# A change to a kernel

A Trainium2 kernel in raw Bass. Each change is traced through the code before it is run; then its result is given, and at the end why.

## The inputs

The reference program's inputs, by name, type and shape:

~~~text
x: float32 [32, 128, 128]
cond_1024: float32 [32, 128]
fside_Bx1x1024x16_0: float32 [32, 1, 128, 16]
itok_B_14_1018: int32 [32]
L0_cond_W_f: float32 [128, 128]
L0_cond_b_f: float32 [128]
L0_cond_W_i: float32 [128, 128]
L0_cond_b_i: float32 [128]
L0_cond_W_h: float32 [128, 128]
L0_cond_b_h: float32 [128]
L1_cond_W_router: float32 [8, 256]
L1_cond_router_bias: float32 [8]
L1_cond_s_w1: float32 [2, 256, 128]
L1_cond_s_w3: float32 [2, 256, 128]
L1_cond_s_w2: float32 [2, 128, 256]
L1_cond_r_w1: float32 [8, 128, 128]
L1_cond_r_w2: float32 [8, 128, 128]
L2_cond_W: float32 [128, 128]
L2_cond_fc_bias: float32 [128]
~~~

## The kernel

This version passes the check below.

~~~python
import concourse.bass as bass
from concourse import mybir
from contextlib import ExitStack
B, S, D = 32, 128, 128
R = 16
E = 8
SHARED = 2
GB = 4
N = GB * S
GROUPS = B // GB
PAD = S + 1
EPS = 1e-8
KEEP = 0.8
BIG = 3.0e38
SU = SHARED * 2
NH = 6
HALF = N // 2
WF, WI, WH = 0, 1, 2
W1, W3, WR = 0, SU, 2 * SU
UPS = 2 * SU + E
X_CHUNKS = ((0, 1), (1, 2), (2, 3), (3, GROUPS))
TILE = 32
COND, BIASES, ROUTER = 0, B, B + 4
ROUTE_BIAS = ROUTER + 2 * TILE
INDEX = ROUTE_BIAS + E
RANK = INDEX + 2
SMALL = RANK + E
GATE_STEPS = 23
SETUP_STEPS = 8
def build(nc, xT, small_in, vT, uD, itok, gatesT, s1T, s3T, s2T, r1T, r2T, wlT, outT):
    F32, F32R, I32 = mybir.dt.float32, mybir.dt.float32r, mybir.dt.int32
    ALU, ACT, AX = mybir.AluOpType, mybir.ActivationFunctionType, mybir.AxisListType
    gate_dram = nc.dram_tensor("gate_dram", [GROUPS, TILE, N], F32, kind="Internal").ap()
    with ExitStack() as ctx:
        def sb(name, shape, dt=F32):
            return ctx.enter_context(nc.sbuf_tensor(name, shape, dt))
        def sem(name):
            return ctx.enter_context(nc.semaphore(name))
        w_gate = sb("w_gate", [128, 3, 128])
        w_raw = sb("w_raw", [128, UPS, 128])
        w_hi = sb("w_hi", [128, UPS, 128], F32R)
        w_lo = sb("w_lo", [128, UPS, 128], F32R)
        w_down = sb("w_down", [128, SU + E, 128])
        w_lin = sb("w_lin", [128, 2 * S])
        small = sb("small", [128, SMALL])
        router = small[:, ROUTER:ROUTER + 2 * TILE].rearrange("p (h e) -> p h e", h=2)
        cond = small[:, COND:COND + B]
        biases = small[:, BIASES:BIASES + 4]
        route_bias = small[:, ROUTE_BIAS:ROUTE_BIAS + E]
        rank = small[:, RANK:RANK + E]
        index = small[:, INDEX:INDEX + 2]
        eps_col = sb("eps_col", [128, 1])
        ones = sb("ones", [128, 128])
        scan_mask = sb("scan_mask", [128, GB * PAD])
        tok_i = sb("tok_i", [128, B], I32)
        tok_f = sb("tok_f", [128, B])
        keep = sb("keep", [128, B])
        all_zero = sb("all_zero", [128, B])
        hit_a = sb("hit_a", [128, B])
        hit_b = sb("hit_b", [128, B])
        gain = sb("gain", [128, B])
        bias2 = sb("bias2", [128, B])
        route_cond = sb("route_cond", [128, GROUPS])
        x_all = sb("x_all", [128, B * S])
        forget = sb("forget", [128, N])
        inp = sb("inp", [128, N])
        gate_sum = sb("gate_sum", [128, N])
        log_sum = sb("log_sum", [128, N])
        inv_sum = sb("inv_sum", [128, N])
        forget_norm = sb("forget_norm", [128, N])
        inp_cand = sb("inp_cand", [128, N])
        new_info = sb("new_info", [128, N])
        log_ret = sb("log_ret", [128, GB * PAD])
        log_cum = sb("log_cum", [128, GB * PAD])
        scaling = sb("scaling", [128, N])
        retained = sb("retained", [128, N])
        rate = sb("rate", [128, GB * PAD])
        carry = sb("carry", [128, GB * PAD])
        pad_one = sb("pad_one", [128, GB * PAD])
        suffix = sb("suffix", [128, GB * PAD])
        decay = sb("decay", [128, GB * PAD])
        x_decay = sb("x_decay", [128, N])
        scaled = sb("scaled", [128, GB * PAD])
        scaled_cum = sb("scaled_cum", [128, GB * PAD])
        hidden = sb("hidden", [128, N])
        x1 = [sb(f"x1_{p}", [128, N]) for p in range(2)]
        x1_hi = [sb(f"x1_hi{p}", [128, N], F32R) for p in range(2)]
        x1_lo = [sb(f"x1_lo{p}", [128, N], F32R) for p in range(2)]
        score_rows = sb("score_rows", [128, S])
        score = sb("score", [128, S])
        t8 = {n: sb(n, [128, GB, E]) for n in
              ("biased", "top1", "ranked1", "one1", "rest", "top2", "ranked2", "one2", "chosen", "kept", "even",
               "gate_a")}
        t1 = {n: sb(n, [128, GB]) for n in
              ("max1", "first1", "max2", "first2", "denom", "denom_eps", "inv_denom", "valid", "gain_valid",
               "fallback")}
        gate_cols = sb("gate_cols", [128, S])
        gate_T = sb("gate_T", [128, S])
        gates = [sb(f"gates{p}", [128, E * N]) for p in range(2)]
        silu = [sb(f"silu{p}", [128, N]) for p in range(2)]
        h_shared = sb("h_shared", [128, SU, N])
        h_gated = [sb(f"h_gated{p}", [128, N]) for p in range(NH)]
        x2 = sb("x2", [128, N])
        v_in = [sb(f"v_in{p}", [GB * R, 128]) for p in range(2)]
        u_in = [sb(f"u_in{p}", [GB * R, N]) for p in range(2)]
        w_eff = [sb(f"w_eff{p}", [128, N]) for p in range(2)]
        x3 = sb("x3", [128, N])
        x2_gain = sb("x2_gain", [128, N])
        out_sb = sb("out_sb", [128, N])
        two_banks = ctx.enter_context(nc.psum_tensor("two_banks", [128, 2, N], F32))
        bank = [two_banks[:, 0, :]] + [ctx.enter_context(nc.psum_tensor(f"bank{i}", [128, N], F32)) for i in range(1, 7)]
        ACC, ROUTE, LINEAR = bank[5], bank[6], two_banks[:, 1, :]
        ROWS, PAIR = 2 * R, 2 * S
        PAIRS = ((bank[1], bank[2]), (bank[3], bank[4]), (bank[0], bank[1]), (bank[2], bank[3]))
        GATE_BANKS = (bank[4], bank[0], bank[1])
        UP = (bank[2], bank[3], bank[4], bank[0], bank[1], bank[2], bank[3], bank[4])
        LAST = (LINEAR, bank[6], bank[0], bank[1])
        wg_loaded, small_loaded, consts_loaded = sem("wg_loaded"), sem("small_loaded"), sem("consts_loaded")
        tok_loaded = sem("tok_loaded")
        s1_loaded, s3_loaded, r1_loaded = sem("s1_loaded"), sem("s3_loaded"), sem("r1_loaded")
        down_loaded = sem("down_loaded")
        x_loaded = [sem(f"x{c}_loaded") for c in range(len(X_CHUNKS))]
        v_loaded = [sem(f"v_loaded{p}") for p in range(2)]
        u_loaded = [sem(f"u_loaded{p}") for p in range(2)]
        gate_stored = sem("gate_stored")
        gates_loaded = [[sem(f"gates_loaded{p}{q}") for q in range(E // 2)] for p in range(2)]
        out_stored = sem("out_stored")
        pool_ready, pads_ready, padding_ready = sem("pool_ready"), sem("pads_ready"), sem("padding_ready")
        keep_ready, kept_counted = sem("keep_ready"), sem("kept_counted")
        setup_step, cond_routed, route_cond_ready = sem("setup_step"), sem("cond_routed"), sem("route_cond_ready")
        shared_split, routed_split = sem("shared_split"), sem("routed_split")
        gates_mm = sem("gates_mm")
        forget_ready, inp_ready, inp_cand_ready = sem("forget_ready"), sem("inp_ready"), sem("inp_cand_ready")
        gate_sum_ready, log_sum_ready, inv_sum_ready = sem("gate_sum_ready"), sem("log_sum_ready"), sem("inv_sum_ready")
        forget_norm_ready, new_info_ready = sem("forget_norm_ready"), sem("new_info_ready")
        rate_ready, carry_ready, suffix_ready = sem("rate_ready"), sem("carry_ready"), sem("suffix_ready")
        decay_ready, x_decay_ready = sem("decay_ready"), sem("x_decay_ready")
        log_ret_ready, log_cum_ready = sem("log_ret_ready"), sem("log_cum_ready")
        scaling_ready, retained_ready = sem("scaling_ready"), sem("retained_ready")
        scaled_ready, scaled_cum_ready, hidden_ready = sem("scaled_ready"), sem("scaled_cum_ready"), sem("hidden_ready")
        x1_ready, x1_hi_ready, x1_lo_ready = sem("x1_ready"), sem("x1_hi_ready"), sem("x1_lo_ready")
        route_mm, score_rows_ready, score_ready = sem("route_mm"), sem("score_rows_ready"), sem("score_ready")
        gate_step, gates_T_ready = sem("gate_step"), sem("gates_T_ready")
        shared_mm, silu_ready, h_shared_ready = sem("shared_mm"), sem("silu_ready"), sem("h_shared_ready")
        expert_mm, gelu_ready, h_gated_ready, down_mm = sem("expert_mm"), sem("gelu_ready"), sem("h_gated_ready"), sem("down_mm")
        x2_ready = sem("x2_ready")
        lowrank_mm, w_eff_ready, linear_mm = sem("lowrank_mm"), sem("w_eff_ready"), sem("linear_mm")
        act2_ready, x3_ready, out_ready = sem("act2_ready"), sem("x3_ready"), sem("out_ready")
        last_x2_ready, last_linear_mm, last_act2_ready = sem("last_x2_ready"), sem("last_linear_mm"), sem("last_act2_ready")
        x2_gain_ready, last_out_ready = sem("x2_gain_ready"), sem("last_out_ready")
        block = ctx.enter_context(nc.Block())
        def cols(g):
            return slice(g * N, (g + 1) * N)
        def seq(t):
            return t[:].rearrange("p (b s) -> p b s", b=GB)
        def backwards(t):
            return t[:, ::-1]
        @block.sync
        def _(sp):
            def load_x(c):
                a, b = X_CHUNKS[c]
                sp.dma_start(x_all[:, a * N:b * N], xT[:, a * N:b * N]).then_inc(x_loaded[c], 16)
            def load_lowrank(g):
                if g >= 2:
                    sp.wait_ge(lowrank_mm, 2 * g - 2)
                sp.dma_start(v_in[g % 2][:], vT[:, g * D:(g + 1) * D]).then_inc(v_loaded[g % 2], 16)
                sp.dma_start(u_in[g % 2][:], uD[:, cols(g)]).then_inc(u_loaded[g % 2], 16)
            def spread_gates(g):
                sp.wait_ge(gates_T_ready, g + 1)
                sp.dma_start(gate_dram[g].rearrange("c (b t) -> b c t", b=GB), gate_T[:]).then_inc(gate_stored, 16)
                sp.wait_ge(gate_stored, 16 * (g + 1))
                if g >= 2:
                    sp.wait_ge(h_gated_ready, E * (g - 1))
                for q in range(E // 2):
                    pair = gate_dram[g, 2 * q:2 * q + 2].rearrange("e t -> (e t)")
                    sp.dma_start(gates[g % 2][:, 2 * q * N:2 * (q + 1) * N],
                                 pair.partition_broadcast(128)).then_inc(gates_loaded[g % 2][q], 16)
            def store(g):
                sp.wait_ge(out_ready, g + 1)
                sp.dma_start(outT[:, cols(g)], out_sb[:]).then_inc(out_stored, 16)
            load_x(0)
            load_x(1)
            sp.dma_start(w_raw[:, W1:W3, :], s1T).then_inc(s1_loaded, 16)
            sp.dma_start(w_raw[:, W3:WR, :], s3T).then_inc(s3_loaded, 16)
            load_lowrank(0)
            sp.dma_start(w_lin[:], wlT).then_inc(consts_loaded, 16)
            sp.dma_start(w_raw[:, WR:UPS, :], r1T).then_inc(r1_loaded, 16)
            sp.dma_start(w_down[:, 0:SU], s2T).then_inc(down_loaded, 16)
            sp.dma_start(w_down[:, SU:], r2T).then_inc(down_loaded, 16)
            load_x(2)
            load_lowrank(1)
            load_x(3)
            spread_gates(0)
            load_lowrank(2)
            spread_gates(1)
            for g in range(2, GROUPS):
                store(g - 2)
                if g + 1 < GROUPS:
                    load_lowrank(g + 1)
                spread_gates(g)
            store(GROUPS - 2)
            for h in range(2):
                sp.wait_ge(last_out_ready, h + 1)
                start = (GROUPS - 1) * N + h * HALF
                sp.dma_start(outT[:, start:start + HALF], x3[:, h * HALF:(h + 1) * HALF]).then_inc(out_stored, 16)
            sp.wait_ge(out_stored, 16 * (GROUPS + 1))
        @block.scalar
        def _(act):
            def load_table(name):
                nc.scalar.preload_act_table_set(name)
            def sigmoids(g):
                act.wait_ge(gates_mm, 3 * g + 1)
                if g >= 1:
                    act.wait_ge(forget_norm_ready, g)
                nc.scalar.activation(forget[:], GATE_BANKS[0][:], ACT.Sigmoid, bias=biases[:, 0:1])\
                    .then_inc(forget_ready, 1)
                act.wait_ge(gates_mm, 3 * g + 2)
                if g >= 1:
                    act.wait_ge(inp_cand_ready, g)
                nc.scalar.activation(inp[:], GATE_BANKS[1][:], ACT.Sigmoid, bias=biases[:, 1:2]).then_inc(inp_ready, 1)
            def inverses(g):
                act.wait_ge(gate_sum_ready, g + 1)
                nc.scalar.activation(log_sum[:], gate_sum[:], ACT.Ln, bias=eps_col[:, 0:1]).then_inc(log_sum_ready, 1)
                act.wait_ge(log_sum_ready, g + 1)
                if g >= 1:
                    act.wait_ge(new_info_ready, g)
                nc.scalar.activation(inv_sum[:], log_sum[:], ACT.Exp, scale=-1.0).then_inc(inv_sum_ready, 1)
            def first_retentions():
                act.wait_ge(forget_norm_ready, 1)
                nc.scalar.activation(seq(log_ret)[:, :, 1:PAD], seq(forget_norm), ACT.Ln, bias=eps_col[:, 0:1])\
                    .then_inc(log_ret_ready, 1)
            def first_scalings():
                act.wait_ge(log_cum_ready, 1)
                for j in range(GB):
                    last = nc.scalar.activation(scaling[:, j * S:(j + 1) * S], log_cum[:, j * PAD:j * PAD + S], ACT.Exp,
                                                scale=-1.0, bias=log_cum[:, j * PAD + S:(j + 1) * PAD])
                last.then_inc(scaling_ready, 1)
                nc.scalar.activation(seq(retained), seq(log_cum)[:, :, 1:PAD], ACT.Exp).then_inc(retained_ready, 1)
            def scores(g):
                act.wait_ge(route_mm, g + 1)
                if g == 0:
                    act.wait_ge(route_cond_ready, 1)
                else:
                    act.wait_ge(score_ready, g)
                nc.scalar.activation(score_rows[:], ROUTE[:, 0:S], ACT.Sigmoid, bias=route_cond[:, g:g + 1])\
                    .then_inc(score_rows_ready, 1)
            def split_x1(g):
                act.wait_ge(x1_ready, g + 1)
                nc.scalar.activation(x1_hi[g % 2][:], x1[g % 2][:], ACT.Copy).then_inc(x1_hi_ready, 1)
            def silus(g):
                for s in range(SU):
                    k = SU * g + s
                    act.wait_ge(shared_mm, k + 1)
                    if k >= 2:
                        act.wait_ge(h_shared_ready, k - 1)
                    nc.scalar.activation(silu[s % 2][:], PAIRS[s][0][:], ACT.Silu).then_inc(silu_ready, 1)
                    if s == 1 and g >= 2:
                        output(g - 2)
            def gelu(g, e):
                act.wait_ge(expert_mm, E * g + e + 1)
                nc.scalar.activation(UP[e][:], UP[e][:], ACT.Gelu).then_inc(gelu_ready, 1)
            def linear(g):
                act.wait_ge(linear_mm, g + 1)
                if g == 0:
                    act.wait_ge(setup_step, SETUP_STEPS)
                for j in range(GB):
                    last = nc.scalar.activation(LINEAR[:, j * S:(j + 1) * S], LINEAR[:, j * S:(j + 1) * S], ACT.Gelu,
                                                bias=bias2[:, GB * g + j:GB * g + j + 1])
                last.then_inc(act2_ready, 1)
            def output(g):
                act.wait_ge(x3_ready, g + 1)
                if g >= 1:
                    act.wait_ge(out_stored, 16 * g)
                for j in range(GB):
                    last = nc.scalar.activation(out_sb[:, j * S:(j + 1) * S], x3[:, j * S:(j + 1) * S], ACT.Copy,
                                                scale=gain[:, GB * g + j:GB * g + j + 1])
                last.then_inc(out_ready, 1)
            load_table("sigmoid_and_others")
            act.dma_start(w_gate[:], gatesT).then_inc(wg_loaded, 16)
            act.dma_start(small[:], small_in).then_inc(small_loaded, 16)
            act.dma_start(tok_i[:], itok.partition_broadcast(128)).then_inc(tok_loaded, 16)
            act.wait_ge(small_loaded, 16)
            act.wait_ge(pads_ready, 4)
            sigmoids(0)
            load_table("natural_log_exp_and_others")
            inverses(0)
            first_retentions()
            act.wait_ge(s1_loaded, 16)
            act.wait_ge(s3_loaded, 16)
            nc.scalar.activation(w_hi[:, W1:WR, :], w_raw[:, W1:WR, :], ACT.Copy).then_inc(shared_split, 1)
            first_scalings()
            load_table("sigmoid_and_others")
            sigmoids(1)
            scores(0)
            for g in range(GROUPS):
                nxt = g + 1 < GROUPS
                if g >= 1 and nxt:
                    load_table("natural_log_exp_and_others")
                    inverses(g + 1)
                load_table("silu_and_others")
                silus(g)
                if g == 0:
                    load_table("natural_log_exp_and_others")
                    inverses(1)
                elif nxt:
                    split_x1(g + 1)
                if nxt:
                    load_table("sigmoid_and_others")
                    if g + 2 < GROUPS:
                        sigmoids(g + 2)
                    if g >= 1:
                        scores(g + 1)
                load_table("gelu_and_others")
                for e in range(E):
                    gelu(g, e)
                    if e == 1 and g >= 1:
                        linear(g - 1)
                if g == 0:
                    split_x1(1)
                    load_table("sigmoid_and_others")
                    scores(1)
            output(GROUPS - 2)
            for j in range(GB):
                act.wait_ge(last_linear_mm, j + 1)
                column = GB * (GROUPS - 1) + j
                nc.scalar.activation(LAST[j][:, 0:S], LAST[j][:, 0:S], ACT.Gelu, bias=bias2[:, column:column + 1])\
                    .then_inc(last_act2_ready, 1)
        @block.gpsimd
        def _(pool):
            nc.gpsimd.memset(ones[:], 1.0).then_inc(pool_ready, 1)
            nc.gpsimd.memset(gate_cols[:], 0.0).then_inc(padding_ready, 1)
            def new_infos(g):
                pool.wait_ge(inv_sum_ready, g + 1)
                pool.wait_ge(inp_cand_ready, g + 1)
                nc.gpsimd.tensor_tensor(new_info[:], inp_cand[:], inv_sum[:], ALU.mult).then_inc(new_info_ready, 1)
            def scale(g):
                pool.wait_ge(suffix_ready, g)
                pool.wait_ge(new_info_ready, g + 1)
                pool.wait_ge(scaled_cum_ready, g)
                nc.gpsimd.tensor_tensor(seq(scaled)[:, :, 1:PAD], seq(suffix)[:, :, 1:PAD], seq(new_info), ALU.mult)\
                    .then_inc(scaled_ready, 1)
            def add_x(g):
                pool.wait_ge(decay_ready, g)
                if g >= 2:
                    pool.wait_ge(x1_ready, g)
                nc.gpsimd.tensor_tensor(seq(x_decay), seq(decay)[:, :, 1:PAD], seq(x_all[:, cols(g)]), ALU.add)\
                    .then_inc(x_decay_ready, 1)
            def split_x1(g):
                pool.wait_ge(x1_hi_ready, g + 1)
                nc.gpsimd.tensor_tensor(x1_lo[g % 2][:], x1[g % 2][:], x1_hi[g % 2][:].bitcast(F32), ALU.subtract)\
                    .then_inc(x1_lo_ready, 1)
            def gate_total(g):
                pool.wait_ge(forget_ready, g + 1)
                pool.wait_ge(inp_ready, g + 1)
                pool.wait_ge(log_sum_ready, g)
                nc.gpsimd.tensor_tensor(gate_sum[:], forget[:], inp[:], ALU.add).then_inc(gate_sum_ready, 1)
            pool.wait_ge(x1_lo_ready, 1)
            gate_total(1)
            for g in range(GROUPS - 1):
                new_infos(g + 1)
                scale(g + 1)
                add_x(g + 1)
                split_x1(g + 1)
                if g + 2 < GROUPS:
                    gate_total(g + 2)
        @block.vector
        def _(dve):
            tt = nc.vector.tensor_tensor
            def normalize(g):
                dve.wait_ge(inv_sum_ready, g + 1)
                tt(forget_norm[:], forget[:], inv_sum[:], ALU.mult).then_inc(forget_norm_ready, 1)
                if g >= 1:
                    dve.wait_ge(forget_norm_ready, g + 1)
                    nc.vector.tensor_scalar(seq(rate)[:, :, 1:PAD], seq(forget_norm), EPS, None, ALU.add)\
                        .then_inc(rate_ready, 1)
            def suffix_product(g):
                dve.wait_ge(rate_ready, g)
                dve.wait_ge(scaled_ready, g)
                nc.vector.tensor_tensor_scan(backwards(suffix), backwards(rate), backwards(pad_one), 1.0, ALU.mult, ALU.add)\
                    .then_inc(suffix_ready, 1)
            def decay_product(g):
                nc.vector.tensor_copy(seq(carry)[:, :, 0:1], cond[:, GB * g:GB * (g + 1)].unsqueeze(2)).then_inc(carry_ready, 1)
                dve.wait_ge(carry_ready, g)
                dve.wait_ge(x_decay_ready, g - 1)
                nc.vector.tensor_tensor_scan(decay[:], rate[:], carry[:], 0.0, ALU.mult, ALU.add).then_inc(decay_ready, 1)
            def first_retention():
                dve.wait_ge(log_ret_ready, 1)
                nc.vector.tensor_tensor_scan(log_cum[:], scan_mask[:], log_ret[:], 0.0, ALU.mult, ALU.add)\
                    .then_inc(log_cum_ready, 1)
            def scaled_sum(g):
                dve.wait_ge(scaled_ready, g + 1)
                nc.vector.tensor_tensor_scan(scaled_cum[:], scan_mask[:], scaled[:], 0.0, ALU.mult, ALU.add)\
                    .then_inc(scaled_cum_ready, 1)
            def first_hidden_state():
                dve.wait_ge(scaled_cum_ready, 1)
                dve.wait_ge(retained_ready, 1)
                for j in range(GB):
                    last = nc.vector.scalar_tensor_tensor(
                        hidden[:, j * S:(j + 1) * S], retained[:, j * S:(j + 1) * S], cond[:, j:j + 1],
                        scaled_cum[:, j * PAD + 1:(j + 1) * PAD], ALU.mult, ALU.add)
                last.then_inc(hidden_ready, 1)
            def first_residual1():
                dve.wait_ge(hidden_ready, 1)
                tt(x1[0][:], hidden[:], x_all[:, cols(0)], ALU.add).then_inc(x1_ready, 1)
            def residual1(g):
                dve.wait_ge(scaled_cum_ready, g + 1)
                dve.wait_ge(x_decay_ready, g)
                tt(seq(x1[g % 2]), seq(scaled_cum)[:, :, 1:PAD], seq(x_decay), ALU.add).then_inc(x1_ready, 1)
            def candidates(g):
                dve.wait_ge(gates_mm, 3 * g + 3)
                dve.wait_ge(inp_ready, g + 1)
                if g >= 1:
                    dve.wait_ge(new_info_ready, g)
                nc.vector.scalar_tensor_tensor(inp_cand[:], GATE_BANKS[2][:], biases[:, 2:3], inp[:], ALU.add, ALU.mult)\
                    .then_inc(inp_cand_ready, 1)
            def turn_scores(g):
                dve.wait_ge(score_rows_ready, g + 1)
                if g >= 1:
                    dve.wait_ge(gates_T_ready, g)
                nc.vector.transpose(score[:], score_rows[:]).then_inc(score_ready, 1)
            sc = score[:].rearrange("p (k c) -> p k c", c=TILE)[:, :, 0:E]
            gate_out = gate_cols[:].rearrange("p (k c) -> p k c", c=TILE)[:, :, 0:E]
            def wide(t):
                return t[:].unsqueeze(2).to_broadcast([128, GB, E])
            def per_expert(t):
                return t.unsqueeze(1).to_broadcast([128, GB, E])
            def gate_link(g, done):
                def link(ins, wait=True):
                    nonlocal done
                    ins.then_inc(gate_step, 1)
                    done += 1
                    if wait:
                        dve.wait_ge(gate_step, GATE_STEPS * g + done)
                return link
            def mark_top(link, a, src):
                link(nc.vector.tensor_reduce(t1["max" + a][:], t8[src][:], AX.X, ALU.max))
                link(tt(t8["top" + a][:], t8[src][:], wide(t1["max" + a]), ALU.is_equal))
            def mark_first(link, a):
                link(tt(t8["ranked" + a][:], t8["top" + a][:], per_expert(rank), ALU.mult))
                link(nc.vector.tensor_reduce(t1["first" + a][:], t8["ranked" + a][:], AX.X, ALU.max))
                link(tt(t8["one" + a][:], t8["ranked" + a][:], wide(t1["first" + a]), ALU.is_equal))
            def top_first(g):
                link = gate_link(g, 0)
                dve.wait_ge(score_ready, g + 1)
                link(tt(t8["biased"][:], sc, per_expert(route_bias), ALU.add))
                mark_top(link, "1", "biased")
            def one_first(g):
                mark_first(gate_link(g, 3), "1")
            def top_second(g):
                link = gate_link(g, 6)
                link(nc.vector.scalar_tensor_tensor(t8["rest"][:], t8["one1"][:], -BIG, t8["biased"][:],
                                                    ALU.mult, ALU.add))
                mark_top(link, "2", "rest")
            def one_second(g):
                mark_first(gate_link(g, 9), "2")
            def chosen_sum(g):
                link = gate_link(g, 12)
                link(tt(t8["chosen"][:], t8["one1"][:], t8["one2"][:], ALU.add))
                link(tt(t8["kept"][:], t8["chosen"][:], sc, ALU.mult))
                link(nc.vector.tensor_reduce(t1["denom"][:], t8["kept"][:], AX.X, ALU.add))
            def chosen_inverse(g):
                link = gate_link(g, 15)
                link(nc.vector.tensor_scalar(t1["denom_eps"][:], t1["denom"][:], 1e-9, None, ALU.add), wait=False)
                link(nc.vector.tensor_scalar(t1["valid"][:], t1["denom"][:], 1e-9, None, ALU.is_gt))
                link(nc.vector.reciprocal(t1["inv_denom"][:], t1["denom_eps"][:]), wait=False)
                link(nc.vector.tensor_scalar(t1["fallback"][:], t1["valid"][:], -0.5, 0.5, ALU.mult, ALU.add))
            def chosen_gates(g):
                link = gate_link(g, 19)
                if g == 0:
                    dve.wait_ge(padding_ready, 1)
                link(tt(t1["gain_valid"][:], t1["inv_denom"][:], t1["valid"][:], ALU.mult), wait=False)
                link(tt(t8["even"][:], t8["chosen"][:], wide(t1["fallback"]), ALU.mult))
                link(tt(t8["gate_a"][:], t8["kept"][:], wide(t1["gain_valid"]), ALU.mult))
                link(tt(gate_out, t8["gate_a"][:], t8["even"][:], ALU.add), wait=False)
            def gates_out(g):
                dve.wait_ge(gate_step, GATE_STEPS * (g + 1))
                if g >= 1:
                    dve.wait_ge(gate_stored, 16 * g)
                nc.vector.transpose(gate_T[:], gate_cols[:]).then_inc(gates_T_ready, 1)
            def shared(g, s):
                k = SU * g + s
                dve.wait_ge(silu_ready, k + 1)
                nc.vector.scalar_tensor_tensor(h_shared[:, s, :], silu[s % 2][:], 1.0 / SHARED, PAIRS[s][1][:],
                                               ALU.mult, ALU.mult).then_inc(h_shared_ready, 1)
            def expert(g, e):
                k = E * g + e
                dve.wait_ge(gelu_ready, k + 1)
                if e % 2 == 0:
                    dve.wait_ge(gates_loaded[g % 2][e // 2], 16 * (g // 2 + 1))
                if k >= NH:
                    dve.wait_ge(down_mm, k - NH + 1)
                tt(h_gated[k % NH][:], UP[e][:], gates[g % 2][:, e * N:(e + 1) * N], ALU.mult).then_inc(h_gated_ready, 1)
            def residual2(g):
                dve.wait_ge(down_mm, E * (g + 1))
                if g >= 1:
                    dve.wait_ge(linear_mm, g)
                nc.vector.scalar_tensor_tensor(x2[:], ACC[:], 1.0 / 4, x1[g % 2][:], ALU.mult, ALU.add)\
                    .then_inc(x2_ready, 1)
            def effective(g):
                dve.wait_ge(lowrank_mm, 2 * g + 2)
                if g == 0:
                    dve.wait_ge(consts_loaded, 16)
                if g >= 2:
                    dve.wait_ge(linear_mm, g - 1)
                nc.vector.scalar_tensor_tensor(w_eff[g % 2][:].rearrange("p (h c) -> p h c", h=2), two_banks[:, :, 0:PAIR],
                                               1.0 / (D * R), w_lin[:].unsqueeze(1).to_broadcast([128, 2, PAIR]),
                                               ALU.mult, ALU.add).then_inc(w_eff_ready, 1)
            def residual3(g):
                dve.wait_ge(act2_ready, g + 1)
                dve.wait_ge(x2_ready, g + 1)
                if g >= 1:
                    dve.wait_ge(out_ready, g)
                tt(x3[:], LINEAR[:], x2[:], ALU.add).then_inc(x3_ready, 1)
            setup = [0]
            def link(ins):
                setup[0] += 1
                ins.then_inc(setup_step, 1)
                dve.wait_ge(setup_step, setup[0])
            nc.vector.memset(eps_col[:], EPS).then_inc(pads_ready, 1)
            nc.vector.memset(seq(log_ret)[:, :, 0:1], 0.0).then_inc(pads_ready, 1)
            nc.vector.memset(seq(scaled)[:, :, 0:1], 0.0).then_inc(pads_ready, 1)
            link(nc.vector.memset(scan_mask[:], 1.0))
            nc.vector.memset(seq(scan_mask)[:, :, 0:1], 0.0).then_inc(pads_ready, 1)
            nc.vector.memset(seq(rate)[:, :, 0:1], 0.0).then_inc(pads_ready, 1)
            nc.vector.memset(carry[:], 0.0).then_inc(pads_ready, 1)
            nc.vector.memset(pad_one[:], 0.0).then_inc(pads_ready, 1)
            dve.wait_ge(pads_ready, 7)
            nc.vector.memset(seq(pad_one)[:, :, 0:1], 1.0).then_inc(pads_ready, 1)
            dve.wait_ge(pads_ready, 8)
            dve.wait_ge(small_loaded, 16)
            nc.vector.tensor_scalar(keep[:], cond, KEEP, None, ALU.is_lt).then_inc(keep_ready, 1)
            link(nc.vector.tensor_scalar(bias2[:], cond, biases[:, 3:4], None, ALU.add))
            dve.wait_ge(forget_ready, 1)
            dve.wait_ge(inp_ready, 1)
            tt(gate_sum[:], forget[:], inp[:], ALU.add).then_inc(gate_sum_ready, 1)
            candidates(0)
            dve.wait_ge(kept_counted, 1)
            link(nc.vector.tensor_scalar(all_zero[:], bank[3][:, 0:B], 0.0, None, ALU.is_equal))
            dve.wait_ge(tok_loaded, 16)
            link(nc.vector.tensor_copy(tok_f[:], tok_i[:]))
            nc.vector.tensor_scalar(hit_a[:], tok_f[:], index[:, 0:1], None, ALU.is_equal)
            link(nc.vector.tensor_scalar(hit_b[:], tok_f[:], index[:, 1:2], None, ALU.is_equal))
            link(tt(hit_a[:], hit_a[:], hit_b[:], ALU.add))
            dve.wait_ge(cond_routed, 1)
            nc.vector.tensor_copy(route_cond[:], bank[2][:, 0:GROUPS]).then_inc(route_cond_ready, 1)
            normalize(0)
            dve.wait_ge(inp_cand_ready, 1)
            tt(new_info[:], inp_cand[:], inv_sum[:], ALU.mult).then_inc(new_info_ready, 1)
            first_retention()
            dve.wait_ge(shared_split, 1)
            tt(w_lo[:, W1:WR, :], w_raw[:, W1:WR, :], w_hi[:, W1:WR, :].bitcast(F32), ALU.subtract)\
                .then_inc(shared_split, 1)
            dve.wait_ge(scaling_ready, 1)
            dve.wait_ge(new_info_ready, 1)
            tt(seq(scaled)[:, :, 1:PAD], seq(scaling), seq(new_info), ALU.mult).then_inc(scaled_ready, 1)
            scaled_sum(0)
            first_hidden_state()
            first_residual1()
            dve.wait_ge(x1_ready, 1)
            nc.vector.tensor_copy(x1_hi[0][:], x1[0][:]).then_inc(x1_hi_ready, 1)
            dve.wait_ge(x1_hi_ready, 1)
            tt(x1_lo[0][:], x1[0][:], x1_hi[0][:].bitcast(F32), ALU.subtract).then_inc(x1_lo_ready, 1)
            candidates(1)
            effective(0)
            def routed_high():
                dve.wait_ge(r1_loaded, 16)
                nc.vector.tensor_copy(w_hi[:, WR:UPS, :], w_raw[:, WR:UPS, :]).then_inc(routed_split, 1)
            def routed_low():
                dve.wait_ge(routed_split, 1)
                tt(w_lo[:, WR:UPS, :], w_raw[:, WR:UPS, :], w_hi[:, WR:UPS, :].bitcast(F32), ALU.subtract)\
                    .then_inc(routed_split, 1)
            def mask_gain():
                link(tt(hit_b[:], all_zero[:], hit_a[:], ALU.mult))
                link(tt(gain[:], hit_b[:], keep[:], ALU.max))
                nc.vector.tensor_scalar(gain[:], gain[:], 1.0, None, ALU.add).then_inc(keep_ready, 1)
                dve.wait_ge(keep_ready, 2)
                assert setup[0] == SETUP_STEPS, setup
            def first_step():
                turn_scores(0)
                top_first(0)
                one_first(0)
                shared(0, 0)
                top_second(0)
                one_second(0)
                shared(0, 1)
                chosen_sum(0)
                chosen_inverse(0)
                shared(0, 2)
                chosen_gates(0)
                gates_out(0)
                shared(0, 3)
                routed_high()
                routed_low()
                normalize(1)
                suffix_product(1)
                candidates(2)
                expert(0, 0)
                expert(0, 1)
                decay_product(1)
                expert(0, 2)
                scaled_sum(1)
                expert(0, 3)
                residual1(1)
                expert(0, 4)
                expert(0, 5)
                expert(0, 6)
                expert(0, 7)
            def second_start():
                turn_scores(1)
                top_first(1)
                one_first(1)
                effective(1)
                top_second(1)
                normalize(2)
                residual2(0)
                suffix_product(2)
                one_second(1)
                shared(1, 0)
                chosen_sum(1)
                chosen_inverse(1)
                decay_product(2)
                shared(1, 1)
                chosen_gates(1)
                scaled_sum(2)
                shared(1, 2)
                gates_out(1)
                residual1(2)
                shared(1, 3)
                mask_gain()
            def start(g):
                nxt = g + 1 < GROUPS
                effective(g)
                if nxt:
                    normalize(g + 1)
                    suffix_product(g + 1)
                residual2(g - 1)
                shared(g, 0)
                if nxt:
                    decay_product(g + 1)
                shared(g, 1)
                if nxt:
                    scaled_sum(g + 1)
                shared(g, 2)
                if nxt:
                    residual1(g + 1)
                shared(g, 3)
            def experts(g):
                nxt = g + 1 < GROUPS
                if g + 2 < GROUPS:
                    candidates(g + 2)
                if nxt:
                    turn_scores(g + 1)
                    top_first(g + 1)
                    one_first(g + 1)
                expert(g, 0)
                if nxt:
                    top_second(g + 1)
                expert(g, 1)
                if nxt:
                    one_second(g + 1)
                expert(g, 2)
                if nxt:
                    chosen_sum(g + 1)
                expert(g, 3)
                residual3(g - 1)
                if nxt:
                    chosen_inverse(g + 1)
                expert(g, 4)
                if nxt:
                    chosen_gates(g + 1)
                expert(g, 5)
                if nxt:
                    gates_out(g + 1)
                expert(g, 6)
                expert(g, 7)
            first_step()
            second_start()
            experts(1)
            for g in range(2, GROUPS):
                start(g)
                experts(g)
            last = GROUPS - 1
            dve.wait_ge(down_mm, E * GROUPS)
            dve.wait_ge(linear_mm, last)
            for h in range(2):
                half = slice(h * HALF, (h + 1) * HALF)
                nc.vector.scalar_tensor_tensor(x2[:, half], ACC[:, half], 1.0 / 4, x1[last % 2][:, half], ALU.mult, ALU.add)\
                    .then_inc(last_x2_ready, 1)
            for j in range(GB):
                dve.wait_ge(last_x2_ready, j // 2 + 1)
                nc.vector.tensor_scalar(x2_gain[:, j * S:(j + 1) * S], x2[:, j * S:(j + 1) * S],
                                        gain[:, GB * last + j:GB * last + j + 1], None, ALU.mult).then_inc(x2_gain_ready, 1)
            dve.wait_ge(out_ready, last)
            for j in range(GB):
                dve.wait_ge(last_act2_ready, j + 1)
                dve.wait_ge(x2_gain_ready, j + 1)
                done = nc.vector.scalar_tensor_tensor(x3[:, j * S:(j + 1) * S], LAST[j][:, 0:S],
                                                      gain[:, GB * last + j:GB * last + j + 1],
                                                      x2_gain[:, j * S:(j + 1) * S], ALU.mult, ALU.add)
                if j % 2:
                    done.then_inc(last_out_ready, 1)
        @block.tensor
        def _(pe):
            def split_product(out, w, g):
                hi, lo = x1_hi[g % 2][:], x1_lo[g % 2][:]
                nc.tensor.matmul(out, w_hi[:, w, :], hi, start=True, stop=False)
                nc.tensor.matmul(out, w_lo[:, w, :], hi, start=False, stop=False)
                return nc.tensor.matmul(out, w_hi[:, w, :], lo, start=False, stop=True)
            def keep_clock(n):
                for _ in range(n):
                    nc.tensor.matmul(LINEAR[:, 0:128], ones[:], ones[:], start=True, stop=True)
            def gate_waits(g, n):
                if g == 1:
                    pe.wait_ge((forget_ready, inp_ready, inp_cand_ready)[n], 1)
                elif g >= 2 and n == 0:
                    pe.wait_ge(h_shared_ready, SU * (g - 2) + 2)
                elif g >= 2 and n == 1:
                    pe.wait_ge(silu_ready, SU * (g - 2) + 3)
                elif g >= 2:
                    pe.wait_ge(h_shared_ready, SU * (g - 2) + 3)
            def gates_pre(g):
                starts = [a for a, _ in X_CHUNKS]
                if g in starts:
                    pe.wait_ge(x_loaded[starts.index(g)], 16)
                for n in (WF, WI, WH):
                    gate_waits(g, n)
                    nc.tensor.matmul(GATE_BANKS[n][:], w_gate[:, n, :], x_all[:, cols(g)], start=True, stop=True)\
                        .then_inc(gates_mm, 1)
            def lowrank(g):
                pe.wait_ge(v_loaded[g % 2], 16 * (g // 2 + 1))
                pe.wait_ge(u_loaded[g % 2], 16 * (g // 2 + 1))
                if g == 0:
                    pe.wait_ge(inp_ready, 2)
                else:
                    pe.wait_ge(h_gated_ready, E * (g - 1) + 4)
                if g >= 2:
                    pe.wait_ge(x3_ready, g - 1)
                for h in range(2):
                    rows = slice(h * ROWS, (h + 1) * ROWS)
                    nc.tensor.matmul(two_banks[:, h, 0:PAIR], v_in[g % 2][rows, :], u_in[g % 2][rows, h * PAIR:(h + 1) * PAIR],
                                     start=True, stop=True, tile_position=(h * ROWS, 0)).then_inc(lowrank_mm, 1)
            def shared_up(g, s):
                if g == 0 and s == 0:
                    pe.wait_ge(shared_split, 2)
                    pe.wait_ge(x1_lo_ready, 1)
                elif s == 0:
                    pe.wait_ge(x1_lo_ready, g + 1)
                if s == 0:
                    pe.wait_ge(*((inp_cand_ready, 2) if g == 0 else (h_gated_ready, E * (g - 1) + 5)))
                elif s == 1:
                    pe.wait_ge(*((setup_step, 3) if g == 0 else (h_gated_ready, E * (g - 1) + 7)))
                elif s == 2:
                    pe.wait_ge(w_eff_ready, g + 1)
                else:
                    pe.wait_ge(h_shared_ready, SU * g + 1)
                split_product(PAIRS[s][0][:], W1 + s, g)
                if s == 0:
                    pe.wait_ge(*((route_cond_ready, 1) if g == 0 else (h_gated_ready, E * (g - 1) + 6)))
                elif s == 1:
                    pe.wait_ge(*((forget_ready, 2) if g == 0 else (h_gated_ready, E * (g - 1) + 8)))
                elif s == 2:
                    pe.wait_ge(silu_ready, SU * g + 1)
                else:
                    pe.wait_ge(silu_ready, SU * g + 2)
                split_product(PAIRS[s][1][:], W3 + s, g).then_inc(shared_mm, 1)
            def shared_down(g, s):
                if g == 0 and s == 0:
                    pe.wait_ge(down_loaded, 32)
                if g >= 1 and s == 0:
                    pe.wait_ge(x2_ready, g)
                pe.wait_ge(h_shared_ready, SU * g + s + 1)
                nc.tensor.matmul(ACC[:], w_down[:, s, :], h_shared[:, s, :], start=(s == 0), stop=False)
            def route(g):
                pe.wait_ge(x1_ready, g + 1)
                if g >= 1:
                    pe.wait_ge(score_rows_ready, g)
                for j in range(GB):
                    last = nc.tensor.matmul(ROUTE[j * TILE:(j + 1) * TILE, 0:S], router[:, 0, :], x1[g % 2][:, j * S:(j + 1) * S],
                                            start=True, stop=True, tile_position=(0, j * TILE))
                last.then_inc(route_mm, 1)
            def up(g, e):
                if g == 0 and e == 0:
                    pe.wait_ge(routed_split, 2)
                last_group = g + 2 >= GROUPS
                if e == 0:
                    pe.wait_ge(silu_ready, SU * g + 4)
                elif e == 1:
                    pe.wait_ge(h_shared_ready, SU * g + 4)
                elif e == 2:
                    pe.wait_ge(*((h_shared_ready, SU * g + 2) if last_group else (forget_ready, g + 3)))
                elif e == 3:
                    pe.wait_ge(*((silu_ready, SU * g + 3) if last_group else (inp_ready, g + 3)))
                elif e == 4:
                    pe.wait_ge(*((h_shared_ready, SU * g + 3) if last_group else (inp_cand_ready, g + 3)))
                else:
                    pe.wait_ge(h_gated_ready, E * g + e - 4)
                split_product(UP[e][:], WR + e, g).then_inc(expert_mm, 1)
            def expert_down(g, e):
                k = E * g + e
                pe.wait_ge(h_gated_ready, k + 1)
                nc.tensor.matmul(ACC[:], w_down[:, SU + e, :], h_gated[k % NH][:], start=False, stop=(e == E - 1))\
                    .then_inc(down_mm, 1)
            def linear(g):
                pe.wait_ge(x2_ready, g + 1)
                pe.wait_ge(w_eff_ready, g + 1)
                if g >= 1:
                    pe.wait_ge(x3_ready, g)
                for j in range(GB):
                    last = nc.tensor.matmul(LINEAR[:, j * S:(j + 1) * S], w_eff[g % 2][:, j * S:(j + 1) * S],
                                            x2[:, j * S:(j + 1) * S], start=True, stop=True)
                last.then_inc(linear_mm, 1)
            def step(g):
                nxt = g + 1 < GROUPS
                shared_up(g, 1)
                if g >= 1:
                    linear(g - 1)
                shared_up(g, 2)
                shared_up(g, 3)
                shared_down(g, 0)
                shared_down(g, 1)
                if g + 2 < GROUPS:
                    gates_pre(g + 2)
                if g >= 1 and nxt:
                    route(g + 1)
                shared_down(g, 2)
                shared_down(g, 3)
                for e in range(5):
                    up(g, e)
                for e in range(E):
                    if e == 5 and g == 0:
                        route(1)
                    if e == 6 and nxt:
                        lowrank(g + 1)
                        shared_up(g + 1, 0)
                    expert_down(g, e)
                    if e + 5 < E:
                        up(g, e + 5)
            pe.wait_ge(pool_ready, 1)
            keep_clock(10)
            pe.wait_ge(wg_loaded, 16)
            gates_pre(0)
            pe.wait_ge(keep_ready, 1)
            nc.tensor.matmul(bank[3][:, 0:B], ones[:], keep[:], start=True, stop=True).then_inc(kept_counted, 1)
            for j in range(GB):
                last = nc.tensor.matmul(bank[2][j * TILE:(j + 1) * TILE, 0:GROUPS], router[:, 1, :],
                                        cond.rearrange("p (g b) -> p b g", b=GB)[:, j, :], start=True, stop=True,
                                        tile_position=(0, j * TILE))
            last.then_inc(cond_routed, 1)
            gates_pre(1)
            keep_clock(4)
            pe.wait_ge(log_cum_ready, 1)
            keep_clock(10)
            pe.wait_ge(scaled_ready, 1)
            keep_clock(10)
            route(0)
            lowrank(0)
            shared_up(0, 0)
            for g in range(GROUPS):
                step(g)
            pe.wait_ge(x3_ready, GROUPS - 1)
            keep_clock(1)
            last = GROUPS - 1
            for j in range(GB):
                pe.wait_ge(last_x2_ready, j // 2 + 1)
                nc.tensor.matmul(LAST[j][:, 0:S], w_eff[last % 2][:, j * S:(j + 1) * S], x2[:, j * S:(j + 1) * S],
                                 start=True, stop=True).then_inc(last_linear_mm, 1)
_OUT = (D, B * S)
def kernel(x, cond_1024, fside_Bx1x1024x16_0, itok_B_14_1018, L0_cond_W_f, L0_cond_b_f, L0_cond_W_i, L0_cond_b_i,
           L0_cond_W_h, L0_cond_b_h, L1_cond_W_router, L1_cond_router_bias, L1_cond_s_w1, L1_cond_s_w3, L1_cond_s_w2,
           L1_cond_r_w1, L1_cond_r_w2, L2_cond_W, L2_cond_fc_bias):
    import numpy as np
    import concourse.bacc as bacc
    from concourse.bass_utils import run_bass_kernel_spmd
    def lay(a, *axes):
        a = np.asarray(a)
        return np.ascontiguousarray(a.transpose(*axes) if axes else a)
    fside = np.asarray(fside_Bx1x1024x16_0)
    s_w1, s_w3, s_w2 = (np.asarray(a) for a in (L1_cond_s_w1, L1_cond_s_w3, L1_cond_s_w2))
    f = np.float32
    k = np.arange(128)
    sides = lay(fside[:, 0].reshape(GROUPS, GB, D, R), 1, 3, 0, 2)
    diagonal = np.zeros((GB, R, GROUPS, GB, D), f)
    for b in range(GB):
        diagonal[b, :, :, b, :] = sides[b]
    padded_router = np.zeros((D, 2, TILE), f)
    padded_router[:, :, :E] = np.asarray(L1_cond_W_router).reshape(E, 2, D).transpose(2, 1, 0)
    arrays = {
        "xT": lay(np.asarray(x).reshape(B * S, D), 1, 0),
        "small": np.concatenate([
            lay(cond_1024, 1, 0),
            np.stack([np.asarray(a) for a in (L0_cond_b_f, L0_cond_b_i, L0_cond_b_h, L2_cond_fc_bias)], 1),
            padded_router.reshape(D, 2 * TILE),
            np.broadcast_to(np.asarray(L1_cond_router_bias), (128, E)),
            np.stack([k, k - D], 1).astype(f),
            np.broadcast_to((E - np.arange(E)).astype(f), (128, E))], 1),
        "vT": sides.reshape(GB * R, GROUPS * D),
        "uD": diagonal.reshape(GB * R, GROUPS * N),
        "itok": lay(itok_B_14_1018),
        "gatesT": lay(np.stack([np.asarray(a) for a in (L0_cond_W_f, L0_cond_W_i, L0_cond_W_h)]), 2, 0, 1),
        "s1T": lay(s_w1.reshape(SU, 128, D), 2, 0, 1),
        "s3T": lay(s_w3.reshape(SU, 128, D), 2, 0, 1),
        "s2T": lay(s_w2.reshape(SHARED, D, 2, 128), 3, 0, 2, 1).reshape(128, SU, D),
        "r1T": lay(L1_cond_r_w1, 2, 0, 1),
        "r2T": lay(L1_cond_r_w2, 2, 0, 1),
        "wlT": np.concatenate([lay(L2_cond_W, 1, 0)] * 2, 1),
    }
    nc = bacc.Bacc("TRN2", target_bir_lowering=False, num_devices=1)
    args = [nc.dram_tensor(f"in_{n}", a.shape, mybir.dt.from_np(a.dtype), kind="ExternalInput").ap()
            for n, a in arrays.items()]
    out = nc.dram_tensor("out_T", _OUT, mybir.dt.float32, kind="ExternalOutput").ap()
    build(nc, *args, out)
    r = run_bass_kernel_spmd(nc, [{f"in_{n}": a for n, a in arrays.items()}], core_ids=[0])
    outT = r.results[0]["out_T"]
    return np.ascontiguousarray(np.asarray(outT).reshape(D, B, S).transpose(1, 2, 0))
~~~

## The check

Each version is built for the chip and then run in the instruction-level simulator with its race detector on. The run must end, and the outputs must be finite and agree with the reference within bounds. A version can fail by a data race, a semaphore race, a deadlock, NaN or inf, wrong values, a read of memory that it has not written, or a refusal by the build. The simulator fills memory that was never written with NaN and refuses most reads of bytes that still belong to an earlier tile.

## Change 1, to the kernel above

~~~diff
--- before.py
+++ after.py
@@ -15,6 +15,7 @@
 SU = SHARED * 2
 NH = 6
 HALF = N // 2
+LATE = 2
 WF, WI, WH = 0, 1, 2
 W1, W3, WR = 0, SU, 2 * SU
 UPS = 2 * SU + E
@@ -41,6 +42,8 @@
         w_hi = sb("w_hi", [128, UPS, 128], F32R)
         w_lo = sb("w_lo", [128, UPS, 128], F32R)
         w_down = sb("w_down", [128, SU + E, 128])
+        down_hi = sb("down_hi", [128, LATE, 128], F32R)
+        down_lo = sb("down_lo", [128, LATE, 128], F32R)
         w_lin = sb("w_lin", [128, 2 * S])
         small = sb("small", [128, SMALL])
         router = small[:, ROUTER:ROUTER + 2 * TILE].rearrange("p (h e) -> p h e", h=2)
@@ -100,6 +103,8 @@
         silu = [sb(f"silu{p}", [128, N]) for p in range(2)]
         h_shared = sb("h_shared", [128, SU, N])
         h_gated = [sb(f"h_gated{p}", [128, N]) for p in range(NH)]
+        gated_hi = sb("gated_hi", [128, LATE, N], F32R)
+        gated_lo = sb("gated_lo", [128, LATE, N], F32R)
         x2 = sb("x2", [128, N])
         v_in = [sb(f"v_in{p}", [GB * R, 128]) for p in range(2)]
         u_in = [sb(f"u_in{p}", [GB * R, N]) for p in range(2)]
@@ -143,6 +148,7 @@
         gate_step, gates_T_ready = sem("gate_step"), sem("gates_T_ready")
         shared_mm, silu_ready, h_shared_ready = sem("shared_mm"), sem("silu_ready"), sem("h_shared_ready")
         expert_mm, gelu_ready, h_gated_ready, down_mm = sem("expert_mm"), sem("gelu_ready"), sem("h_gated_ready"), sem("down_mm")
+        down_split, gated_hi_ready, gated_lo_ready = sem("down_split"), sem("gated_hi_ready"), sem("gated_lo_ready")
         x2_ready = sem("x2_ready")
         lowrank_mm, w_eff_ready, linear_mm = sem("lowrank_mm"), sem("w_eff_ready"), sem("linear_mm")
         act2_ready, x3_ready, out_ready = sem("act2_ready"), sem("x3_ready"), sem("out_ready")
@@ -259,6 +265,12 @@
             def gelu(g, e):
                 act.wait_ge(expert_mm, E * g + e + 1)
                 nc.scalar.activation(UP[e][:], UP[e][:], ACT.Gelu).then_inc(gelu_ready, 1)
+            def gated_high(g, i):
+                act.wait_ge(h_gated_ready, E * (g + 1) - LATE + i + 1)
+                if g >= 2:
+                    act.wait_ge(down_mm, E * g - LATE + i + 1)
+                nc.scalar.activation(gated_hi[:, i, :], h_gated[(E * (g + 1) - LATE + i) % NH][:], ACT.Copy)\
+                    .then_inc(gated_hi_ready, 1)
             def linear(g):
                 act.wait_ge(linear_mm, g + 1)
                 if g == 0:
@@ -315,6 +327,12 @@
                     gelu(g, e)
                     if e == 1 and g >= 1:
                         linear(g - 1)
+                    if e == 5 and g == 0:
+                        act.wait_ge(down_loaded, 32)
+                        nc.scalar.activation(down_hi[:], w_down[:, SU + E - LATE:], ACT.Copy).then_inc(down_split, 1)
+                if 1 <= g < GROUPS - 1:
+                    for i in range(LATE):
+                        gated_high(g, i)
                 if g == 0:
                     split_x1(1)
                     load_table("sigmoid_and_others")
@@ -356,13 +374,24 @@
                 nc.gpsimd.tensor_tensor(gate_sum[:], forget[:], inp[:], ALU.add).then_inc(gate_sum_ready, 1)
             pool.wait_ge(x1_lo_ready, 1)
             gate_total(1)
+            def gated_low(g, i):
+                pool.wait_ge(gated_hi_ready, LATE * (g - 1) + i + 1)
+                nc.gpsimd.tensor_tensor(gated_lo[:, i, :], h_gated[(E * (g + 1) - LATE + i) % NH][:],
+                                        gated_hi[:, i, :].bitcast(F32), ALU.subtract).then_inc(gated_lo_ready, 1)
             for g in range(GROUPS - 1):
+                if g >= 1:
+                    for i in range(LATE):
+                        gated_low(g, i)
                 new_infos(g + 1)
                 scale(g + 1)
                 add_x(g + 1)
                 split_x1(g + 1)
                 if g + 2 < GROUPS:
                     gate_total(g + 2)
+                if g == 0:
+                    pool.wait_ge(down_split, 1)
+                    nc.gpsimd.tensor_tensor(down_lo[:], w_down[:, SU + E - LATE:], down_hi[:].bitcast(F32), ALU.subtract)\
+                        .then_inc(down_split, 1)
         @block.vector
         def _(dve):
             tt = nc.vector.tensor_tensor
@@ -797,6 +826,16 @@
                 split_product(UP[e][:], WR + e, g).then_inc(expert_mm, 1)
             def expert_down(g, e):
                 k = E * g + e
+                i = e - (E - LATE)
+                if i >= 0 and 1 <= g < GROUPS - 1:
+                    pe.wait_ge(down_split, 2)
+                    pe.wait_ge(gated_hi_ready, LATE * (g - 1) + i + 1)
+                    nc.tensor.matmul(ACC[:], down_hi[:, i, :], gated_hi[:, i, :], start=False, stop=False)
+                    nc.tensor.matmul(ACC[:], down_lo[:, i, :], gated_hi[:, i, :], start=False, stop=False)
+                    pe.wait_ge(gated_lo_ready, LATE * (g - 1) + i + 1)
+                    nc.tensor.matmul(ACC[:], down_hi[:, i, :], gated_lo[:, i, :], start=False, stop=(e == E - 1))\
+                        .then_inc(down_mm, 1)
+                    return
                 pe.wait_ge(h_gated_ready, k + 1)
                 nc.tensor.matmul(ACC[:], w_down[:, SU + e, :], h_gated[k % NH][:], start=False, stop=(e == E - 1))\
                     .then_inc(down_mm, 1)
~~~

### Trace

1. The diff, in order:
 - `LATE = 2`, a constant.
 - `down_hi`, `down_lo`: [128, 2, 128] F32R in SBUF, 1024 B per partition each.
 - `gated_hi`, `gated_lo`: [128, 2, 512] F32R in SBUF, 4096 B per partition each.
 - Semaphores `down_split`, `gated_hi_ready`, `gated_lo_ready`.
 - ScalarE `gated_high(g, i)`: copies `h_gated` of experts 6 and 7 into `gated_hi`, called after the gelu loop for g = 1..6.
 - ScalarE at g = 0, e = 5: copies the last two slices of `w_down` into `down_hi`.
 - GpSimd `gated_low(g, i)`: placed at the top of the loop body for g >= 1. The `down_lo` subtraction is placed at the end of the body for g = 0.
 - TensorE `expert_down`: for g = 1..6 and e = 6, 7, three F32R matmuls into ACC (`bank[5]`) replace one fp32 matmul.

2. Space. The large parts in bytes per partition are: `w_raw`, `w_hi`, `w_lo` 24576; `x_all` 16384; the eight gate buffers 16384; `gates` 32768; `h_gated` 12288; the x1 family 12288. With every other tensor the old total is about 187,700. The growth of 10,240 gives about 197,950. The Trainium skill puts usable SBUF at about 208 KiB, or 212,992, on trn2. This fits by more than 5 KiB. Three more semaphores join roughly ninety, under the 256 on the core, of which some are reserved.

3. Operand legality. ScalarE writes F32R from fp32 in SBUF, as `split_x1` does. GpSimd reads `w_down`, `h_gated` and bitcast F32R tensors and writes F32R, all in SBUF with no PSUM operand. The matmuls pair F32R with F32R; [128,128] against [128,512] fills exactly one 2 KiB bank. The flags are `start=False` throughout and the group was opened by `shared_down(g, 0)`, so the bits are set and all three products add. Legal.

4. `down_hi` and `down_lo`. Are they written before their first read? ScalarE waits `down_loaded` 32 (two DMAs of 16), writes `down_hi`, and raises `down_split` to 1. GpSimd waits for 1, writes `down_lo`, and raises it to 2. TensorE runs `pe.wait_ge(down_split, 2)`. The second increment is ordered after the first by GpSimd's own wait, so no other increment can meet either wait.

5. Can the g = 0 wait on `down_split` block? ScalarE reaches it after `gelu(0, 5)`, which needs `expert_mm` 6, hence `up(0, 5)` and `h_gated_ready` 1. VectorE's `expert(0, 0)` comes before `decay_product(1)`. GpSimd has already issued `new_infos(1)`, `scale(1)`, `add_x(1)`, `split_x1(1)` and `gate_total(2)` ahead of this wait in program order. However, `split_x1(1)` on GpSimd waits `x1_hi_ready` 2, which ScalarE gives only after all of gelu(0, ·). So GpSimd reaches the down split later, when `down_split` is already 1. No cycle arises here.

6. Reuse of `gated_hi`. For g = 2, i = 0, `gated_high` waits `down_mm` 8*2-2+0+1 = 15, which is `expert_down(1, 6)`. That matmul waited for `gated_lo_ready` 1, so GpSimd's read of `gated_hi` is also over. For i = 1 the value is 16. For g = 6 the values are 47 and 48, both from group 5. The overwrite is ordered.

7. Reuse of `gated_lo` and `h_gated`. `gated_low(2, 0)` waits `gated_hi_ready` 3, raised after `down_mm` 15, so the old reader has finished. VectorE overwrites `h_gated[k % 6]` after `down_mm` k-5. The increment for a late expert sits on the third matmul, after both converters. These are closed.

8. Counts. `gated_hi_ready` goes 1, 2 for g = 1, 3, 4 for g = 2, and 11, 12 for g = 6. `gated_low` and TensorE use the same formula. GpSimd's loop runs g = 0..6, with `if g >= 1` giving 1..6, which matches ScalarE.

9. The new neighbours on GpSimd. Does placing `gated_low(g, ·)` ahead of `new_infos(g + 1)` hold back something that the experts of group g need? Trip g = 1 by hand:
 - GpSimd's order is `gated_low(1, 0)`, `gated_low(1, 1)`, `new_infos(2)`, `scale(2)`, `add_x(2)`, `split_x1(2)`.
 - `gated_low(1, 0)` begins with `pool.wait_ge(gated_hi_ready, 1)`.
 - The only incrementer is ScalarE's `gated_high(1, 0)`, which waits `h_gated_ready` 8*2-2+0+1 = 15.
 - Value 15 comes from `expert(1, 6)` on VectorE, inside `experts(1)`.

10. VectorE before `experts(1)`. `second_start()` contains `suffix_product(2)`, which waits `scaled_ready` 2. That value is given by group 0 and `scale(1)`, so it passes. It then calls `scaled_sum(2)`, which is `dve.wait_ge(scaled_ready, 3)`. The third increment of `scaled_ready` can only come from GpSimd's `scale(2)`; VectorE's own increment was the first and `scale(1)` was the second. `scale(2)` stands behind `gated_low(1, ·)`.

11. The chain closes: `scaled_sum(2)` on VectorE needs `scale(2)`. GpSimd holds it behind `gated_low(1, 0)`, which needs `gated_high(1, 0)`. That needs `expert(1, 6)`, which follows `scaled_sum(2)` on VectorE. Could any queue pass a wait? The waits are sequencer waits in one in-order stream per engine, so `scale(2)` is not reached. `decay_product(2)` waits only for `x_decay_ready` 1, from `add_x(1)`, and so does not stop VectorE earlier.

12. A second cycle of the same origin: TensorE's `shared_up(2, 0)` waits `x1_lo_ready` 3, from GpSimd's `split_x1(2)`, before `expert_down(1, 6)`. It is not needed for the first stop.

13. Does anything fail earlier? Group 0 uses the old `expert_down` path, since `1 <= g` is false. The new accesses before the stop are `down_hi` and `down_lo`, closed in step 4. No race or unwritten read is found on that stretch.

14. Weighing: the buffers and counters are consistent, but the order on GpSimd makes a cycle through three engines at g = 1. It depends on no timing and contains no optional wait, so it is certain on every schedule. The forecast is a hang in group 1, before any output is stored complete.

Verdict before the run: it deadlocks (chance of passing: 2 in 100).

### Result

The version deadlocked.

~~~text
DeadlockException: Deadlock detected!
simulate(): machine quiescent with 15 timeline(s) still parked — deadlock:
  Core 0: DVE waits for PL, PL waits for ACT, ACT waits for DVE.
  Core 0: DVE is stuck at I-1062 (TensorScalarPtr, kernel.py:421): scaled_ready (Sem154) is 2 and must be >= 3. PL I-719 (TensorTensor, kernel.py:358) would add 1, but comes 5 instructions after I-710, where PL is stuck; 5 more instructions would add to it.
  Core 0: PL is stuck at I-710 (TensorTensor, kernel.py:379): gated_hi_ready (Sem173) is 0 and must be >= 1. ACT I-307 (Activation, kernel.py:272) would add 1, but comes 22 instructions after I-272, where ACT is stuck; 11 more instructions would add to it.
  Core 0: ACT is stuck
~~~

## Why change 1 failed

Another version passed the same check. Against the failing version:

~~~diff
--- before.py
+++ after.py
@@ -379,9 +379,6 @@
                 nc.gpsimd.tensor_tensor(gated_lo[:, i, :], h_gated[(E * (g + 1) - LATE + i) % NH][:],
                                         gated_hi[:, i, :].bitcast(F32), ALU.subtract).then_inc(gated_lo_ready, 1)
             for g in range(GROUPS - 1):
-                if g >= 1:
-                    for i in range(LATE):
-                        gated_low(g, i)
                 new_infos(g + 1)
                 scale(g + 1)
                 add_x(g + 1)
@@ -392,6 +389,9 @@
                     pool.wait_ge(down_split, 1)
                     nc.gpsimd.tensor_tensor(down_lo[:], w_down[:, SU + E - LATE:], down_hi[:].bitcast(F32), ALU.subtract)\
                         .then_inc(down_split, 1)
+                else:
+                    for i in range(LATE):
+                        gated_low(g, i)
         @block.vector
         def _(dve):
             tt = nc.vector.tensor_tensor
~~~

The pool loop issues `gated_low(g, i)` ahead of `new_infos(g + 1)` and `scale(g + 1)`. At g = 1 GpSimd stops at `pool.wait_ge(gated_hi_ready, 1)`. The message shows this: I-710, semaphore 0, needed 1. The count on VectorE's side is plain: `scaled_ready` has 2 increments, VectorE's own for group 0 and `scale(1)`. The third comes from `scale(2)`, I-719, behind I-710.

VectorE is parked in `scaled_sum(2)` within `second_start()`. ScalarE must reach `gated_high(1, 0)`, I-307, but is stuck at I-272, waiting for VectorE. The message is cut there. Likely the place is `split_x1(2)`: its `act.wait_ge(x1_ready, g + 1)` needs 3, which `residual1(2)` gives after `scaled_sum(2)`. Even past it, `gated_high(1, 0)` needs `h_gated_ready` 15, from `expert(1, 6)`, also later on VectorE.

The rule comes from the code and the message: each engine meets its waits in its written order, so an increment behind a blocked wait never comes. The repair deletes the calls at the loop top and puts them in the `else:` at its end, after `scale(g + 1)` and `split_x1(g + 1)`. That cures the cycle. A chip would hang too (not run): the Trainium skill's page on debugging hangs names unsatisfiable semaphore waits as a cause, and nothing in the cycle depends on the simulator.

The trace in hindsight. The forecast was right. Steps 9 to 11 decided it, by the same GpSimd and VectorE waits as in the message.

Step 12, "A second cycle of the same origin", is false. TensorE does wait for `split_x1(2)`, but nothing that GpSimd needs waits back: `expert(1, 6)` and `expert(1, 7)` need `down_mm` 9 and 10, given by `expert_down(1, 0)` and `expert_down(1, 1)`, both before `shared_up(2, 0)`.

Step 11, "waits only for `x_decay_ready` 1", is false: `decay_product(2)` also waits for `carry_ready` 2, met by VectorE's own copy.

Step 11 goes through `expert(1, 6)`, a true dependency, but leaves out the earlier ScalarE stop, 22 instructions before `gated_high(1, 0)`. The pass of the moved calls supports, for the simulator, the buffer reuse in steps 4, 6 and 7.

To carry over. When a change adds a wait to an engine's loop, list the increments that stand behind it in that engine's order, and check that the producer of the awaited value, with everything before it on its own engine, needs none of them.
